# A change to a kernel

A Trainium2 kernel in raw Bass. Each change is traced through the code before it is run; then its result is given, and at the end why.

## The inputs

From the reference program:

~~~python
kernel_name = 'mk_xattn_ffn_d1_seqx_r2_6088c4'
~~~

The reference program's inputs, by name, type and shape:

~~~text
x: float32 [2, 2048, 512]
ctx_1024: float32 [2, 128, 512]
mask_Bx1xSxS2_fk0: float32 [2, 1, 2048, 128]
L0_xattn_wq_w: float32 [512, 512]
L0_xattn_wq_b: float32 [512]
L0_xattn_wk_w: float32 [512, 512]
L0_xattn_wk_b: float32 [512]
L0_xattn_wv_w: float32 [512, 512]
L0_xattn_wv_b: float32 [512]
L0_xattn_wo_w: float32 [512, 512]
L0_xattn_wo_b: float32 [512]
L0_ffn_w_freq_real: float32 [512, 512]
L0_ffn_w_freq_imag: float32 [512, 512]
L0_ffn_bias: float32 [512]
~~~

## The kernel

This version passes the check below. Parts that the changes do not touch are left out, as marked.

~~~python
from contextlib import ExitStack
import concourse.bass as bass
from concourse import mybir
ALU = mybir.AluOpType
ACT = mybir.ActivationFunctionType
AX = mybir.AxisListType
F32 = mybir.dt.float32
F32R = mybir.dt.float32r
F16 = mybir.dt.float16
D = 512
NB = 2
S = 2048
KEYS = 128
CH = 256
NC = NB * S // CH
NS = 4 * NC
V0, V1 = 2, NS + 16
NEG = 1e9
MASK_SCALE = 1e-9 / 32.0 ** 0.5 / 8.0
EPS = 1e-5
NX = 7
NM = 4
NT = 2
NZ = 3
NO = 8
SQ = 8.0
SO = 16.0
def plan():
    fills, slots, held = [], {}, []
    lead = [("W1", 0), ("CT", 0), ("CT", 1), ("K", 0), ("ST", 0), ("Q", 0, 0), ("Q", 0, 1), ("S", 0),
            ("W1", 1), ("Q", 0, 2), ("S", 1), ("K", 1), ("Q", 0, 3), ("ST", 1), ("Q", 1, 0), ("S", 2),
            ("Q", 1, 1), ("Q", 1, 2), ("Q", 1, 3)]
    front = []
    for f in lead:
        if f[0] == "S":
            front += [("S", f[1], 0), ("S", f[1], 1)]
        else:
            front.append(("G", len(fills)))
            fills.append(f)
    early = {
        2: [("V", 0), ("ST", 2)], 3: [("V", 1)],
        4: [("U", 0)], 5: [("U", 1)], 6: [("U", 2)], 7: [("U", 3)],
        8: [("M", 0)], 9: [("M", 1)], 10: [("M", 2)], 11: [("M", 3)],
    }
    queries = {2: [(2, 0), (2, 1)], 3: [(2, 2)], 4: [(2, 3), (3, 0)], 5: [(3, 1)], 6: [(3, 2), (3, 3)]}
    for v in range(V0, V1):
        c, r = divmod(v, 4)
        mid = {
            0: [("WO", c - 2, 0)],
            1: [("WO", c - 2, 1)],
            2: [("FF", c - 3, 0)],
            3: [("FF", c - 3, 1)],
        }[r]
        mid = [f for f in mid if 0 <= f[1] < NC] + early.get(v, [])
        late = [("Q",) + f for f in queries.get(v, [divmod(v + 9, 4)]) if f[0] < NC]
        base = len(fills)
        fills += mid + late
        mids = list(range(base, base + len(mid)))
        lates = list(range(base + len(mid), len(fills)))
        items = []
        if 0 <= v - 2 < NS:
            items += [("PT", v - 2, 0), ("PT", v - 2, 1)]
        items += [("G", n) for n in mids]
        if 0 <= v + 1 < NS:
            items += [("S", v + 1, 0), ("S", v + 1, 1)]
        if 0 <= v - 3 < NS:
            items += [("PV", v - 3)]
        items += [("G", n) for n in lates]
        slots[v] = (items, held, mids)
        held = lates
    return fills, front, slots
def stats_slot(c, t):
    return 3 + t if c == 4 else 4 * (c - 4) + 2 + t
def small_slot(c):
    return 2 if c == 3 else 4 * (c - 3)
def hi_slot(c):
    return 3 if c == 3 else 5 if c == 4 else 4 * (c - 3)
def lo_slot(c):
    return 3 if c == 3 else 4 * (c - 3) + 2
def bo_slot(c):
    return c + 5 if c < 5 else 4 * (c - 3) + 3
def build(nc, x, xt, ctx_in, mask, wq, bq, wk, bk, wv, bv, wo, bo, lparts, tables, bf, eye, sums, pick, out):
    fills, front, slots = plan()
    at = {f: n for n, f in enumerate(fills)}
    with ExitStack() as stack:
        def sem(name):
            return stack.enter_context(nc.semaphore(name))
        base = 16512
        top = nc.sbuf_usable_end
        stack.enter_context(nc.sbuf_tensor("arena", [128, (top - base) // 4 - 16], F32))
        pos = [base]
        def sb(name, shape, dt, where=None):
            n = 2 if dt == F16 else 4
            for s in shape[1:]:
                n *= s
            n = (n + 31) // 32 * 32
            a = pos[0] if where is None else where
            if where is None:
                pos[0] += n
            assert a + n <= top, (name, a + n, top)
            return nc.alloc_sbuf_tensor_at(name, shape, dt, offset=a), a
        xs, _ = sb("xs", [128, NX, 2, D], F32)
        xtr, _ = sb("xtr", [128, NT, 4, CH], F32)
# ... lines 104 to 117 left out
        ks, _ = sb("ks", [128, 4, 4, NB, KEYS], F16)
        vs, _ = sb("vs", [128, NB, D], F32)
        ident, _ = sb("ident", [128, 128], F32)
        ms, _ = sb("ms", [128, NM, 2, KEYS], F32)
        zs, _ = sb("zs", [128, NZ, 2, 4, KEYS], F32)
        pt, a_pt = sb("pt", [128, 2, 4, CH], F32)
        rec, a_rec = sb("rec", [128, 2, CH], F32)
        rzb, _ = sb("rzb", [128, 2, 8, 32], F32)
        cn, a_cn = sb("cn", [128, 2, CH], F32)
        ch, a_ch = sb("ch", [128, 2, 4, CH], F16)
        cl, a_cl = sb("cl", [128, 2, 4, CH], F16)
# ... lines 129 to 175 left out
        bank = [stack.enter_context(nc.psum_tensor(f"bank{i}", [128, 512], F32)) for i in range(8)]
        A, PB, CX, G = bank[0:2], bank[2:4], bank[4], bank[5:8]
# ... lines 178 to 189 left out
        g_done, sc_done, pt_done, pv_done = (sem(n) for n in ("g_done", "sc_done", "pt_done", "pv_done"))
        g_hi, ex_done, pt_copied, ch_done = (sem(n) for n in ("g_hi", "ex_done", "pt_copied", "ch_done"))
        w_hi, w_sc, rc_done = sem("w_hi"), sem("w_sc"), sem("rc_done")
        h1_done, h2_done, st_done, wz_hi = (sem(n) for n in ("h1_done", "h2_done", "st_done", "wz_hi"))
        g_free, tt_done, eq_done, mn_done = (sem(n) for n in ("g_free", "tt_done", "eq_done", "mn_done"))
        rz_done, cn_done, s1_done, a1_done, s2_done, a2_done, w_lo = (
            sem(n) for n in ("rz_done", "cn_done", "s1_done", "a1_done", "s2_done", "a2_done", "w_lo"))
        u_done, wz_lo, l0_done, m_hi, m_lo, b_zero, l2_done, l_hi, o_lo = (sem(n) for n in ("u_done", "wz_lo", "l0_done", "m_hi", "m_lo", "b_zero", "l2_done", "l_hi", "o_lo"))
        p_l1, p_l2, p_zero = (sem(n) for n in ("p_l1", "p_l2", "p_zero"))
        p_const, p_ms, p_nb, p_cl, p_st, p_xb, p_r2, p_x1b, p_sm, l_done, p_rz = (
            sem(n) for n in ("p_const", "p_ms", "p_nb", "p_cl", "p_st", "p_xb", "p_r2", "p_x1b", "p_sm", "l_done", "p_rz"))
# ... lines 201 to 204 left out
        def tile_of(c, t):
            return 2 * c + t
# ... lines 207 to 209 left out
        def w_view(w):
            return w.rearrange("(k p) n -> p k n", p=128)
        def stack_head(eng, c, j):
            for k, src in enumerate((qh, ql, qh)):
                eng.dma_start(qs[c % 2][32 * k:32 * k + 32, :, j, :],
                              src[32 * j:32 * j + 32, c % 2, :, :]).then_inc(d_q[c % 2], 16)
        def stack_k(eng, between):
            for k in range(3):
                if k == 2:
                    eng.wait_ge(g_free, at["K", 1] + 1)
                else:
                    eng.wait_ge(g_hi, hi_count[at["K", 1]])
                src = kl if k == 2 else kh
                for j in range(4):
                    eng.dma_start(ks[32 * k:32 * k + 32, :, j, :, :],
                                  src[32 * j:32 * j + 32, :, :, :]).then_inc(d_ks, 16)
                between[k]()
        def row(v):
            return v.rearrange("(o n) -> o n", o=1).broadcast_to([128, D])
        block = stack.enter_context(nc.Block())
        @block.sync
        def _(sp):
            def load_x(c):
                if c >= NX:
                    sp.wait_ge(g_free, at["WO", c - NX, 1] + 1)
                sp.dma_start(xs[:, c % NX], x_d[:, c]).then_inc(d_x[c % NX], 16)
            def load_xt(c):
                if c == NT:
                    sp.wait_ge(l0_done, 1)
                elif c > NT:
                    sp.wait_ge(p_l1, c - NT)
                sp.dma_start(xtr[:, c % NT], xt[:, c]).then_inc(d_xt[c % NT], 16)
            def load_mask(c):
                if c >= NM:
                    sp.wait_ge(tt_done, 2 * (4 * (c - NM) + 3) + 2)
                sp.dma_start(ms[:, c % NM], m_d[:, c]).then_inc(d_m[c % NM], 16)
            def stack_q(c):
                sp.wait_ge(g_free, at["Q", c, 3] + 1)
                if c >= 2:
                    sp.wait_ge(sc_done, 2 * (4 * (c - 2) + 3) + 2)
                for j in range(4):
                    stack_head(sp, c, j)
            def turn_x1n(c, t):
                n = tile_of(c, t)
                if c == NC - 1:
                    sp.wait_ge(g_done, at["Q", c, 3] + 1)
                    sp.wait_ge(h2_done, n + 1)
                    sp.dma_start_transpose(lasth[:, t], x1nh[:, t]).then_inc(d_t2[t], 16)
                    sp.wait_ge(l2_done, t + 1)
                    sp.dma_start_transpose(lastl[:, t], x1nl[:, t]).then_inc(d_t2[t], 16)
                    return
                sp.wait_ge(p_l2, n + 1)
                if c >= 1:
                    sp.wait_ge(g_done, at["FF", c - 1, t] + 1)
                for src, dst in ((x1nh, x1h), (x1nl, x1l)):
                    sp.dma_start_transpose(dst[:, t], src[:, t]).then_inc(d_t2[t], 16)
            def store(c, t):
                n = tile_of(c, t)
                sp.wait_ge(g_free, at["FF", c, t] + 1)
                sp.dma_start(o_d[:, n], x1[:, n % NO, :]).then_inc(d_o[n % NO], 16)
            def load_parts(i):
                sp.dma_start(lp[:, 4 * i:4 * i + 4, :], lparts[:, 4 * i:4 * i + 4, :]).then_inc(d_lp[i], 16)
            def load_half(dst, w, i, done):
                n = slice(256 * i, 256 * i + 256)
                sp.dma_start(dst[:, :, n], w_view(w)[:, :, n]).then_inc(done[i], 16)
            load_half(wqs, wq, 0, d_wq)
            load_x(0)
            load_xt(0)
            sp.dma_start(ident[:], eye).then_inc(d_eye, 16)
            sp.dma_start(cxs[:], ctx_in.rearrange("b k d -> k b d")).then_inc(d_cx, 16)
            load_half(wks, wk, 0, d_wk)
# ... lines 281 to 304 left out
            for v in range(V0, V1):
                c, r = divmod(v, 4)
                if v == 5:
                    stack_q(2)
                if r == 0 and 0 <= c - 3 < NC - 1:
                    turn_x1n(c - 3, 1)
                if r == 0 and 3 <= c + 2 < NC:
                    load_mask(c + 2)
                if r == 0 and 0 <= c - 4 < NC:
                    store(c - 4, 1)
                if r == 0 and 5 <= c + 4 < NC:
                    load_xt(c + 4)
                if r == 3 and 0 <= c - 2 < NC - 1:
                    turn_x1n(c - 2, 0)
                if r in (1, 2) and c - 2 == NC - 1:
                    turn_x1n(c - 2, r - 1)
                if r == 3 and 5 <= c + 5 < NC:
                    load_x(c + 5)
                if r == 3 and 0 <= c - 3 < NC:
                    store(c - 3, 0)
                if r == 3 and 3 <= c + 2 < NC:
                    stack_q(c + 2)
            for i in range(NO):
                sp.wait_ge(d_o[i], 16 * len(range(i, 2 * NC, NO)))
        @block.tensor
        def _(pe):
            def split_mm(o, pairs):
                mm = []
                for (h, l), (m, n) in pairs:
                    mm += [(h, m), (h, n), (l, m)]
                for i, (a, b) in enumerate(mm):
                    last = pe.matmul(o, a, b, start=(i == 0), stop=(i == len(mm) - 1))
                return last
            def full_mm(o, pairs, first=True):
                for i, (a, b) in enumerate(pairs):
                    last = pe.matmul(o, a, b, start=(first and i == 0), stop=(i == len(pairs) - 1))
                return last
            def stat_rows(o, c):
                pe.wait_ge(p_st, c + 1)
                for t in range(2):
                    last = pe.transpose(o[:, 256 + 128 * t:384 + 128 * t], stok[:, c % 2, t], ident[:])
                return last
            def fill(n):
                kind, c, *rest = fills[n]
                f = rest[0] if rest else 0
                o = G[n % 3]
                if n >= 3:
                    pe.wait_ge(g_free, n - 2)
                if kind == "CT":
                    if c == 0:
                        pe.wait_ge(d_eye, 16)
                        pe.wait_ge(d_cx, 16)
                    for k in range(4):
                        last = pe.transpose(o[:, 128 * k:128 * k + 128], cxs[:, c, 128 * k:128 * k + 128], ident[:])
                elif kind == "K":
                    pe.wait_ge(d_wk[c], 16)
                    pe.wait_ge(g_free, at["CT", 1] + 1)
                    for i in range(2):
                        g = 128 * (2 * c + i)
                        last = full_mm(o[:, 256 * i:256 * i + 256],
                                       [(wks[:, k, g:g + 128], cxt[:, k]) for k in range(4)])
                elif kind == "W1":
                    n1 = slice(256 * c, 256 * c + 256)
                    if c == 0:
                        pe.wait_ge(d_sel, 3 * 16)
                    pe.matmul(o[:, 0:256], selb[:], bqb[:, n1], start=True, stop=False)
                    pe.wait_ge(w_lo, c + 1)
                    last = full_mm(o[:, 0:256], [(selh[:], w[:, k, n1]) for w in (wqh, wql) for k in range(4)], False)
                elif kind == "ST":
                    last = stat_rows(o, c)
                elif kind == "V":
                    pe.wait_ge(d_wv, 16)
                    last = full_mm(o[:], [(cxt[:, k, c, :], wvs[:, k, :]) for k in range(4)])
                elif kind == "U":
                    pe.wait_ge(l_done if c < 2 else l_hi, 6)
                    pe.wait_ge(d_tb, 16)
                    u, dt = divmod(c, 2)
                    for k in range(2):
                        pairs = []
                        for part in range(2):
                            lhs = lp[:, 4 * (2 * u + part), 256 * k + 128 * dt:256 * k + 128 * dt + 128]
                            pairs.append((lhs, tb[:, 2 * part + k, :]))
                        last = full_mm(o[:, 256 * k:256 * k + 256], pairs)
                elif kind == "M":
                    pe.wait_ge(g_free, at["U", 3] + 1)
                    for k in range(2):
                        last = full_mm(o[:, 256 * k:256 * k + 256],
                                       [(us[:, p, 128 * c:128 * c + 128], tb[:, p, :]) for p in (k, 2 + k)])
                elif kind == "Q":
                    pe.wait_ge(w_lo, f // 2 + 1)
                    if c == 0:
                        pe.wait_ge(l0_done, 1)
                    else:
                        pe.wait_ge(p_l1, c)
                    g = slice(128 * f, 128 * f + 128)
                    mm = []
                    for k in range(4):
                        mm += [(wqh[:, k, g], xth[:, c % 2, k]), (wql[:, k, g], xth[:, c % 2, k]),
                               (wqh[:, k, g], xtl[:, c % 2, k])]
                    for i, (a, b) in enumerate(mm):
                        pe.matmul(o[:, 0:256], a, b, start=(i == 0), stop=False)
                    pe.wait_ge(wz_lo, f // 2 + 1)
                    pe.wait_ge(st_done, c + 1)
                    last = pe.matmul(o[:, 0:256], wz[:, g], srow[:, c % 2], start=False, stop=True)
                    if f == 2 and 3 <= c + 1 < NC:
                        last = stat_rows(o, c + 1)
                elif kind == "WO":
                    pe.wait_ge(o_lo, 2)
                    pe.wait_ge(ch_done, 4 * c + 4)
                    pe.wait_ge(p_cl, 4 * c + 4)
                    g = slice(128 * f, 128 * f + 128)
                    last = split_mm(o[:], [((ch[:, c % 2, k, g], cl[:, c % 2, k, g]), (woh[:, k, :], wol[:, k, :]))
                                           for k in range(4)])
                elif kind == "FF":
                    pe.wait_ge(m_lo, 4)
                    pe.wait_ge(d_t2[f], 32 * (c + 1))
                    h, l = (lasth, lastl) if c == NC - 1 else (x1h, x1l)
                    last = split_mm(o[:], [((h[:, f, k, :], l[:, f, k, :]), (mh[:, k, :], ml[:, k, :]))
                                           for k in range(4)])
                last.then_inc(g_done, 1)
            def scores(s, t):
                n = 2 * s + t
                c, g = divmod(s, 4)
                if n >= 2:
                    pe.wait_ge(tt_done, n - 1)
                if c == 0:
                    pe.wait_ge(kb_hi, 4 * (g // 2 + 1))
                    pe.wait_ge(kb_lo, 4 * (g // 2 + 1))
                    pe.wait_ge(g_free, at["Q", 0, g] + 1)
                    tok = slice(128 * t, 128 * t + 128)
                    for j in range(4):
                        last = full_mm(A[n % 2][:, 128 * j:128 * j + 128],
                                       [(qh[:, 0, g, tok], kbd[:, 0, g, j, :]), (ql[:, 0, g, tok], kbd[:, 0, g, j, :]),
                                        (qh[:, 0, g, tok], kbd[:, 1, g, j, :])])
                    last.then_inc(sc_done, 1)
                    return
                if s == 4:
                    pe.wait_ge(d_ks, 12 * 16)
                if g == 0:
                    pe.wait_ge(d_q[c % 2], 12 * 16 * ((c + 1) // 2))
                for j in range(4):
                    last = pe.matmul(A[n % 2][:, 128 * j:128 * j + 128], qs[c % 2][0:96, g, j, 128 * t:128 * t + 128],
                                     ks[0:96, g, j, c // (NC // NB), :], start=True, stop=True)
                last.then_inc(sc_done, 1)
            def turn(s, f):
                n = 2 * s + f
                pe.wait_ge(ex_done, s + 1)
                if n >= 2:
                    pe.wait_ge(pt_copied, n - 1)
                for i in range(2):
                    for t in range(2):
                        a = 256 * i + 128 * t
                        last = pe.transpose(PB[f][:, a:a + 128], zs[:, s % NZ, t, 2 * f + i, :], ident[:])
                last.then_inc(pt_done, 1)
            def weigh(s):
                c, g = divmod(s, 4)
                b = c // (NC // NB)
                pe.wait_ge(pt_copied, 2 * s + 2)
                if s >= 1:
                    pe.wait_ge(cn_done, s)
                else:
                    pe.wait_ge(g_free, at["V", 0] + 1)
                pe.wait_ge(p_rz, s + 1)
                for t in range(2):
                    pe.transpose(CX[:, 256 + 128 * t:384 + 128 * t],
                                 rzb[:, s % 2, 4 * t:4 * t + 4, :], ident[:])
                for j in range(4):
                    h = 32 * (4 * g + j)
                    last = pe.matmul(CX[32 * j:32 * j + 32, 0:256], vs[:, b, h:h + 32],
                                     pt[:, s % 2, j, :], start=True, stop=True)
                last.then_inc(pv_done, 1)
            def zeros(count):
                for i in range(count):
                    pe.matmul(CX[:, 0:256], qh[:, 1, 0, 0:128], qh[:, 1, 1, :], start=True, stop=True)
            pe.wait_ge(p_zero, 3)
            zeros(28)
            for item in front + [i for v in range(V0, V1) for i in slots[v][0]]:
                if item[0] == "S":
                    scores(*item[1:])
                elif item[0] == "G":
                    if fills[item[1]] == ("K", 0):
                        zeros(10)
                    fill(item[1])
                elif item[0] == "PT":
                    turn(*item[1:])
                else:
                    weigh(item[1])
        @block.scalar
        def _(act):
            def stat_copy(src, c):
                if c == 0:
                    act.wait_ge(p_zero, 3)
                return act.copy(srow[0:64, c % 2], src[0:64, 256:512])
            def hi(n):
                kind, c, *rest = fills[n]
                if kind == "ST":
                    act.wait_ge(g_done, n + 1)
                    stat_copy(G[n % 3], c).then_inc(st_done, 1)
                if n not in hi_count:
                    return
                f = rest[0] if rest else 0
                src = G[n % 3]
                act.wait_ge(g_done, n + 1)
                if kind in ("U", "M"):
                    if c >= 2 or kind == "M":
                        act.wait_ge(g_free, (at[kind, c - 2] if c >= 2 else at["U", c + 2]) + 1)
                    last = act.copy(od[:, c % 2], src[:, 256:512])
                elif kind == "K":
                    if c == 0:
                        act.wait_ge(d_b, 16)
                    for i in range(2):
                        g = 2 * c + i
                        last = act.activation(kh[:, g].rearrange("p b k -> p (b k)"), src[:, 256 * i:256 * i + 256],
                                              ACT.Identity, bias=bkc[:, g:g + 1])
                elif kind == "W1":
                    last = act.copy(wz[:, 256 * c:256 * c + 256], src[:, 0:256])
                elif kind == "Q":
                    if f == 2 and 3 <= c + 1 < NC:
                        stat_copy(src, c + 1).then_inc(st_done, 1)
                    if f == 0 and c == 2:
                        act.wait_ge(sc_done, 8)
                    if f == 0 and c >= 3:
                        act.wait_ge(d_q[c % 2], 12 * 16 * ((c - 1) // 2))
                    last = act.copy(qh[:, c % 2, f, :], src[:, 0:256])
                last.then_inc(g_hi, 1)
            def high_m(c):
                act.wait_ge(g_free, at["M", c] + 1)
                act.activation(mh[:, c, :], mf[:], ACT.Identity, scale=SO / D).then_inc(m_hi, 1)
            def split_hi(c):
                act.wait_ge(d_xt[c % NT], 16 * (c // NT + 1))
                if c >= 2:
                    act.wait_ge(g_done, at["Q", c - 2, 3] + 1)
                act.copy(xth[:, c % 2], xtr[:, c % NT]).then_inc(h1_done, 1)
            def norm_hi2(c, t):
                n = tile_of(c, t)
                act.wait_ge(g_free, at["WO", c, t] + 1)
                if c >= 1:
                    act.wait_ge(d_t2[t], 32 * c)
                act.copy(x1nh[:, t], x1[:, n % NO, :]).then_inc(h2_done, 1)
            def exps(s, t):
                if t == 0:
                    act.wait_ge(p_nb, s + 1)
                for j in range(4):
                    z = zs[:, s % NZ, t, j, :]
                    i = 4 * t + j
                    last = act.activation(z, z, ACT.Exp, bias=nbias[:, s % 4, i:i + 1], scale=-NEG,
                                          accum_out=zsum[:, s % 4, i:i + 1])
                if t == 1:
                    last.then_inc(ex_done, 1)
            def copy_pt(s, f):
                act.wait_ge(pt_done, 2 * s + f + 1)
                if f == 0 and s >= 2:
                    act.wait_ge(pv_done, s - 1)
                act.copy(pt[:, s % 2, 2 * f:2 * f + 2, :], PB[f][:]).then_inc(pt_copied, 1)
            def copy_rec(s):
                act.wait_ge(pv_done, s + 1)
                act.copy(rec[:, s % 2, :], CX[:, 256:512]).then_inc(rc_done, 1)
            def ctx_hi(s):
                c, g = divmod(s, 4)
                act.wait_ge(cn_done, s + 1)
                if g == 0 and c >= 2:
                    act.wait_ge(g_done, at["WO", c - 2, 1] + 1)
                act.copy(ch[:, c % 2, g, :], cn[:, s % 2, :]).then_inc(ch_done, 1)
            act.dma_start(bkc[:], bk).then_inc(d_b, 16)
            act.dma_start(selh[:], sums).then_inc(d_sel, 16)
            act.dma_start(selb[:], pick).then_inc(d_sel, 16)
            act.wait_ge(b_zero, 1)
            act.dma_start(bqb[0:1, :], bq.rearrange("(o n) -> o n", o=1)).then_inc(d_sel, 16)
            def high_q(i):
                n = slice(256 * i, 256 * i + 256)
                act.wait_ge(d_wq[i], 16)
                act.activation(wqh[:, :, n], wqs[:, :, n], ACT.Identity, scale=SQ).then_inc(w_hi, 1)
# ... lines 577 to 579 left out
            hi(at["K", 0])
            hi(at["ST", 0])
            high_q(1)
            hi(at["Q", 0, 0])
# ... lines 584 to 590 left out
            hi(at["Q", 0, 3])
            hi(at["ST", 1])
            split_hi(2)
            hi(at["Q", 1, 0])
# ... lines 595 to 599 left out
            for v in range(V0, V1):
                c, r = divmod(v, 4)
                held, mids = slots[v][1:]
                if 0 <= v - 4 < NS:
                    copy_rec(v - 4)
                if 2 <= v - 1 < NS:
                    exps(v - 1, 0)
                if 0 <= v - 2 < NS:
                    copy_pt(v - 2, 0)
                    copy_pt(v - 2, 1)
                if v == 2:
                    act.wait_ge(d_wo, 16)
                    act.activation(wos[:], wos[:], ACT.Identity, scale=SO).then_inc(w_sc, 1)
                    act.wait_ge(w_sc, 1)
                    act.copy(woh[:], wos[:]).then_inc(w_hi, 1)
                if 2 <= v - 1 < NS:
                    exps(v - 1, 1)
                if 0 <= v - 4 < NS:
                    ctx_hi(v - 4)
                if 0 <= v - 9 < 4:
                    high_m(v - 9)
                for n in held + mids:
                    hi(n)
                if r == 1 and 0 <= c - 2 < NC:
                    norm_hi2(c - 2, 0)
                if r == 2 and 0 <= c - 2 < NC:
                    norm_hi2(c - 2, 1)
                for a in range(3, NC):
# ... lines 628 to 630 left out
        def _(dve):
            def lo(n):
                kind, c, *rest = fills[n]
                f = rest[0] if rest else 0
                src = G[n % 3]
                if n in hi_count:
                    dve.wait_ge(g_hi, hi_count[n])
                elif kind == "ST":
                    dve.wait_ge(st_done, c + 1)
                else:
                    dve.wait_ge(g_done, n + 1)
                if kind == "CT":
                    last = dve.tensor_copy(cxt[:, :, c], src[:].rearrange("p (k n) -> p k n", k=4))
                elif kind == "V":
                    dve.wait_ge(d_bv, 16)
                    last = dve.tensor_tensor(vs[:, c, :], src[:], bvb[:], ALU.add)
                elif kind == "U":
                    dve.wait_ge(o_lo, 2)
                    dve.bn_stats(stu[:], src[:, 0:256]).then_inc(u_done, 1)
                    dve.wait_ge(u_done, 2 * c + 1)
                    dve.bn_aggr(agu[:], stu[:]).then_inc(u_done, 1)
                    dve.wait_ge(u_done, 2 * c + 2)
                    for i, o in enumerate((ALU.add, ALU.subtract)):
                        last = dve.scalar_tensor_tensor(out=us[:, c, 256 * i:256 * i + 256], in0=src[:, 0:256],
                                                        scalar=agu[:, 0:1], in1=od[:, c % 2], op0=ALU.subtract, op1=o)
                elif kind == "M":
                    if c >= 1:
                        dve.wait_ge(m_lo, c)
                    for i, o in enumerate((ALU.add, ALU.subtract)):
                        last = dve.tensor_tensor(mf[:, 256 * i:256 * i + 256], src[:, 0:256], od[:, c % 2], o)
                elif kind == "K":
                    for i in range(2):
                        g = 2 * c + i
                        last = dve.scalar_tensor_tensor(
                            out=kl[:, g].rearrange("p b k -> p (b k)"), in0=src[:, 256 * i:256 * i + 256],
                            scalar=bkc[:, g:g + 1], in1=kh[:, g].rearrange("p b k -> p (b k)"),
                            op0=ALU.add, op1=ALU.subtract)
                elif kind == "W1":
                    z = wz[32:64, 256 * c:256 * c + 256]
                    dve.tensor_tensor(z, src[32:64, 0:256], z, ALU.subtract).then_inc(wz_lo, 1)
                    dve.wait_ge(wz_lo, c + 1)
                    dve.engine_nop().then_inc(g_free, 1)
                    return
                elif kind == "ST":
                    dve.engine_nop().then_inc(g_free, 1)
                    return
                elif kind == "Q":
                    last = dve.tensor_tensor(ql[:, c % 2, f, :], src[:, 0:256], qh[:, c % 2, f, :], ALU.subtract)
                elif kind == "WO":
                    n1 = tile_of(c, f)
                    dve.wait_ge(p_xb, n1 + 1)
                    if n1 >= NO:
                        dve.wait_ge(d_o[n1 % NO], 16 * (n1 // NO))
                    last = dve.scalar_tensor_tensor(out=x1[:, n1 % NO, :], in0=src[:], scalar=1.0 / SO,
                                                    in1=xs[:, c % NX, f, :], op0=ALU.mult, op1=ALU.add)
                elif kind == "FF":
                    n1 = tile_of(c, f)
                    dve.wait_ge(p_x1b, n1 + 1)
                    last = dve.scalar_tensor_tensor(out=x1[:, n1 % NO, :], in0=src[:], scalar=rs2[:, n1 % NO:n1 % NO + 1],
                                                    in1=x1[:, n1 % NO, :], op0=ALU.mult, op1=ALU.add)
                last.then_inc(g_free, 1)
            def low_m(c):
                dve.wait_ge(m_hi, c + 1)
                dve.scalar_tensor_tensor(out=ml[:, c, :], in0=mf[:], scalar=SO / D, in1=mh[:, c, :],
                                         op0=ALU.mult, op1=ALU.subtract).then_inc(m_lo, 1)
            def mask_mul(s, t):
                n = 2 * s + t
                c = s // 4
                dve.wait_ge(sc_done, n + 1)
                dve.wait_ge(p_ms, c + 1)
                if t == 0 and s >= NZ:
                    dve.wait_ge(pt_done, 2 * (s - NZ) + 2)
                dve.tensor_tensor(zs[:, s % NZ, t], A[n % 2][:].rearrange("p (h k) -> p h k", h=4),
                                  ms[:, c % NM, t, :].unsqueeze(1).broadcast_to([128, 4, KEYS]),
                                  ALU.mult).then_inc(tt_done, 1)
            def zero_to_neg(s):
                z = zs[:, s % NZ].rearrange("p t h k -> p (t h k)")
                dve.wait_ge(tt_done, 2 * s + 2)
                dve.scalar_tensor_tensor(out=z, in0=z, scalar=0.0, in1=z, op0=ALU.is_equal,
                                         op1=ALU.subtract).then_inc(eq_done, 1)
            def least(s):
                dve.wait_ge(eq_done, s + 1)
                dve.tensor_reduce(nmin[:, s % 4, :], zs[:, s % NZ].rearrange("p t h k -> p (t h) k"),
                                  AX.X, ALU.min).then_inc(mn_done, 1)
            def recip(s):
                dve.wait_ge(ex_done, s + 1)
                dve.reciprocal(rz[:, s % 4, :], zsum[:, s % 4, :]).then_inc(rz_done, 1)
            def ctx_norm(s):
                dve.wait_ge(rc_done, s + 1)
                if s >= 2:
                    dve.wait_ge(p_cl, s - 1)
                dve.tensor_tensor(cn[:, s % 2, :], CX[:, 0:256], rec[:, s % 2, :], ALU.mult).then_inc(cn_done, 1)
            def split_lo0():
                dve.wait_ge(h1_done, 1)
                dve.tensor_tensor(xtl[:, 0], xtr[:, 0], xth[:, 0], ALU.subtract).then_inc(l0_done, 1)
            def stats1(c, t):
                n = tile_of(c, t)
                if t == 0:
                    dve.wait_ge(d_x[c % NX], 16 * (c // NX + 1))
                    if c >= 2:
                        dve.wait_ge(p_st, c - 1)
                if n >= 2:
                    dve.wait_ge(a1_done, n - 1)
                dve.bn_stats(st1[:, t, :], xs[:, c % NX, t, :]).then_inc(s1_done, 1)
            def mean1(c, t):
                n = tile_of(c, t)
                dve.wait_ge(s1_done, n + 1)
                dve.bn_aggr(ag1[:, c % 2, t, :], st1[:, t, :]).then_inc(a1_done, 1)
            def fold(n):
                q, i = divmod(n, 3)
                o1, o2 = ((ALU.add, ALU.add), (ALU.subtract, ALU.add),
                          (ALU.add, ALU.subtract), (ALU.subtract, ALU.subtract))[q]
                a, b, o = ((0, 1, o1), (2, 3, o1), (0, 2, o2))[i]
                if i == 0:
                    dve.wait_ge(d_lp[q], 16)
                if i == 2:
                    dve.wait_ge(l_hi, n - 6)
                a, b = 4 * q + a, 4 * q + b
                dve.tensor_tensor(lp[:, a, :], lp[:, a, :], lp[:, b, :], o).then_inc(l_hi, 1)
            def last_lo2(t):
                n = tile_of(NC - 1, t)
                dve.wait_ge(h2_done, n + 1)
                dve.tensor_tensor(x1nl[:, t], x1[:, n % NO, :], x1nh[:, t], ALU.subtract).then_inc(l2_done, 1)
            def moments(c):
                for stats in (stats1, mean1):
                    for t in range(2):
                        stats(c, t)
            def spread_k(h):
                dve.wait_ge(p_kz, 1)
                dve.wait_ge(g_free, at["K", h] + 1)
                for j in range(4):
                    q = slice(32 * j, 32 * j + 32)
                    dve.tensor_copy(kbd[q, 1, 2 * h:2 * h + 2, j, :], kl[q, 2 * h:2 * h + 2, 0, :]).then_inc(kb_lo, 1)
            def stats2(c, t):
                n = tile_of(c, t)
                dve.wait_ge(g_free, at["WO", c, t] + 1)
                if n >= 2:
                    dve.wait_ge(p_r2, n - 1)
                dve.bn_stats(st2[:, t, :], x1[:, n % NO, :]).then_inc(s2_done, 1)
            def mean2(c, t):
                n = tile_of(c, t)
                dve.wait_ge(s2_done, n + 1)
                dve.bn_aggr(ag2[:, t, :], st2[:, t, :]).then_inc(a2_done, 1)
            def low_q(i):
                n = slice(256 * i, 256 * i + 256)
                dve.wait_ge(w_hi, i + 1)
                dve.scalar_tensor_tensor(out=wql[:, :, n], in0=wqs[:, :, n], scalar=SQ, in1=wqh[:, :, n],
                                         op0=ALU.mult, op1=ALU.subtract).then_inc(w_lo, 1)
            dve.memset(bqb[:], 0.0).then_inc(b_zero, 1)
            low_q(0)
# ... lines 781 to 787 left out
            spread_k(0)
            lo(at["ST", 0])
            lo(at["Q", 0, 0])
            lo(at["Q", 0, 1])
# ... lines 792 to 805 left out
            lo(at["Q", 0, 3])
            lo(at["ST", 1])
            moments(3)
            lo(at["Q", 1, 0])
# ... lines 810 to 812 left out
            for v in range(V0, V1):
# ... lines 814 to 818 left out
                if 0 <= v < NS:
                    zero_to_neg(v)
                if 0 <= v - 4 < NS:
                    ctx_norm(v - 4)
                if 0 <= v < NS:
                    least(v)
                if 0 <= v - 9 < 4:
                    low_m(v - 9)
                for n in held + mids:
                    lo(n)
                tasks = []
                tasks += [(stats1, mean1, a, t) for a in range(4, NC) for t in range(2) if stats_slot(a, t) == v]
                if r == 0 and 0 <= c - 2 < NC:
                    tasks.append((stats2, mean2, c - 2, 0))
                if r == 1 and 0 <= c - 2 < NC:
                    tasks.append((stats2, mean2, c - 2, 1))
                for stats, _, *ct in tasks:
                    stats(*ct)
                if 0 <= v - 2 < NS:
                    recip(v - 2)
                for _, mean, *ct in tasks:
                    mean(*ct)
                if c - 2 == NC - 1 and r < 2:
                    last_lo2(r)
                if v in (3, 4):
# ... lines 844 to 846 left out
        def _(pool):
            small = [0]
            def step(ins):
                small[0] += 1
                ins.then_inc(p_sm, 1)
                pool.wait_ge(p_sm, small[0])
            def stat_cols(c):
# ... lines 854 to 861 left out
                if c >= 2:
                    pool.wait_ge(st_done, c - 1)
                z = stok[:, c % 2, :, 0:64].rearrange("p t (u w) -> p t u w", u=2)[:, :, :, 0:2]
                step(pool.tensor_copy(z, h16[:].unsqueeze(2).broadcast_to([128, 2, 2, 2])))
                pool.tensor_tensor(stok[:, c % 2, :, 2:4], a, h16[:], ALU.subtract).then_inc(p_st, 1)
            def split_lo(c):
                pool.wait_ge(h1_done, c + 1)
                pool.tensor_tensor(xtl[:, c % 2], xtr[:, c % NT], xth[:, c % 2], ALU.subtract).then_inc(p_l1, 1)
            def add_bo(c, t):
                if c == 0 and t == 0:
                    pool.wait_ge(d_bb, 2 * 16)
                pool.wait_ge(a1_done, 2 * c + t + 1)
                z = xs[:, c % NX, t, :]
                pool.tensor_tensor(z, z, bob[:], ALU.add).then_inc(p_xb, 1)
            def rstd2(c, t):
                n = tile_of(c, t)
                pool.wait_ge(a2_done, n + 1)
                step(pool.tensor_scalar(ve2[:, t:t + 1], ag2[:, t, 1:2], EPS, SO * SO, ALU.add, ALU.mult))
                if n >= NO:
                    pool.wait_ge(g_free, at["FF", (n - NO) // 2, t] + 1)
                pool.tensor_tensor(rs2[:, n % NO:n % NO + 1], ve2[:, t:t + 1], half[:, 0, 0:1], ALU.pow).then_inc(p_r2, 1)
            def norm_lo2(c, t):
                n = tile_of(c, t)
                pool.wait_ge(h2_done, n + 1)
                pool.tensor_tensor(x1nl[:, t], x1[:, n % NO, :], x1nh[:, t], ALU.subtract).then_inc(p_l2, 1)
            def add_bf(c, t):
                n = tile_of(c, t)
                pool.wait_ge(s2_done, n + 1)
                if c == NC - 1:
                    pool.wait_ge(l2_done, t + 1)
                else:
                    pool.wait_ge(p_l2, n + 1)
                pool.wait_ge(p_r2, n + 1)
                z = x1[:, n % NO, :]
                pool.tensor_tensor(z, z, bfb[:], ALU.add).then_inc(p_x1b, 1)
            def scale_mask(c):
                pool.wait_ge(d_m[c % NM], 16 * (c // NM + 1))
                pool.wait_ge(p_st, c + 1)
                for t in range(2):
                    z = ms[:, c % NM, t]
                    last = pool.tensor_scalar(z, z, rs1[:, c % 4, t:t + 1], MASK_SCALE, ALU.mult, ALU.mult)
                last.then_inc(p_ms, 1)
            def bias(s):
                pool.wait_ge(mn_done, s + 1)
                if s >= 4:
                    pool.wait_ge(ex_done, s - 3)
                pool.tensor_scalar(nbias[:, s % 4, :], nmin[:, s % 4, :], NEG, None, ALU.mult).then_inc(p_nb, 1)
            def spread(s):
                pool.wait_ge(rz_done, s + 1)
                if s >= 2:
                    pool.wait_ge(pv_done, s - 1)
                pool.tensor_copy(rzb[:, s % 2], rz[:, s % 4, :].unsqueeze(2).broadcast_to([128, 8, 32])).then_inc(p_rz, 1)
            def ctx_lo(s):
                c, g = divmod(s, 4)
                pool.wait_ge(ch_done, s + 1)
                pool.tensor_tensor(cl[:, c % 2, g, :], cn[:, s % 2, :], ch[:, c % 2, g, :],
                                   ALU.subtract).then_inc(p_cl, 1)
            def fold(n):
                q, i = divmod(n, 3)
                o1, o2 = ((ALU.add, ALU.add), (ALU.subtract, ALU.add),
                          (ALU.add, ALU.subtract), (ALU.subtract, ALU.subtract))[q]
                a, b, o = ((0, 1, o1), (2, 3, o1), (0, 2, o2))[i]
                if i == 0:
                    pool.wait_ge(d_lp[q], 16)
                if i == 2:
                    pool.wait_ge(l_done, n)
                a, b = 4 * q + a, 4 * q + b
                pool.tensor_tensor(lp[:, a, :], lp[:, a, :], lp[:, b, :], o).then_inc(l_done, 1)
            def last_lo2(t):
                n = tile_of(NC - 1, t)
                pool.wait_ge(h2_done, n + 1)
                pool.tensor_tensor(x1nl[:, t], x1[:, n % NO, :], x1nh[:, t], ALU.subtract).then_inc(l2_done, 1)
            def low_o():
                pool.wait_ge(w_hi, 3)
                for i in range(2):
                    k = slice(2 * i, 2 * i + 2)
                    pool.tensor_tensor(wol[:, k], wos[:, k], woh[:, k], ALU.subtract).then_inc(o_lo, 1)
            def spread_k(h):
                pool.wait_ge(g_hi, hi_count[at["K", h]])
                for j in range(4):
                    q = slice(32 * j, 32 * j + 32)
                    pool.tensor_copy(kbd[q, 0, 2 * h:2 * h + 2, j, :],
                                     kh[q, 2 * h:2 * h + 2, 0, :]).then_inc(kb_hi, 1)
                    pool.wait_ge(kb_hi, 4 * h + j + 1)
# ... lines 946 to 973 left out
            for v in range(V0, V1):
                c, r = divmod(v, 4)
                if 0 <= v - 3 < NS:
                    spread(v - 3)
                for a in range(5, NC):
                    if small_slot(a) == v:
                        stat_cols(a)
                if r == 1 and 0 <= c - 3 < NC:
                    add_bf(c - 3, 0)
                    add_bf(c - 3, 1)
                if r == 1 and 0 <= c - 2 < NC:
                    rstd2(c - 2, 0)
                if r == 2 and 0 <= c - 2 < NC:
                    rstd2(c - 2, 1)
                if r == 2 and 0 <= c - 2 < NC - 1:
                    norm_lo2(c - 2, 0)
                if r == 3 and 0 <= c - 2 < NC - 1:
                    norm_lo2(c - 2, 1)
                if 0 <= v < NS:
                    bias(v)
                if 0 <= v - 4 < NS:
                    ctx_lo(v - 4)
                for a in (3, 4):
                    if small_slot(a) == v:
                        stat_cols(a)
                for a in range(NC):
                    if bo_slot(a) == v:
                        add_bo(a, 0)
                        add_bo(a, 1)
                if r == 0 and 2 <= c + 1 < NC:
                    scale_mask(c + 1)
                for a in range(3, NC):
# ... lines 1006 to 1009 left out
def frequencies():
    import numpy as np
    return np.concatenate([np.arange(0, D // 2, 2), np.arange(1, D // 2, 2)])
# ... lines 1013 to 1018 left out
    def four(m):
        return [m[np.ix_(p, p)].copy(), m[np.ix_(q, p)].copy(), m[np.ix_(p, q)].copy(), m[np.ix_(q, q)].copy()]
# ... lines 1021 to 1034 left out
def select_rows():
    import numpy as np
    sums, pick = np.zeros((128, 128), np.float16), np.zeros((128, 128), np.float32)
    sums[:, [0, 2, 32]] = -1.0
    pick[0, [1, 3, 33]] = SQ
    return sums, pick
def dft_tables():
    import numpy as np
    n = D // 2
    kj = np.outer(frequencies(), np.arange(n)) % D
    c, s = np.cos(2 * np.pi * kj / D), np.sin(2 * np.pi * kj / D)
    c[0] = 0.5
    s[0] = 1.0 - 2.0 * (np.arange(n) % 2)
    t = np.concatenate([c, s]).astype(np.float32).reshape(4, 128, n).transpose(1, 0, 2)
    return np.ascontiguousarray(t)
def kernel(x, ctx_1024, mask_Bx1xSxS2_fk0, L0_xattn_wq_w, L0_xattn_wq_b, L0_xattn_wk_w, L0_xattn_wk_b,
# ... lines 1051 to 1066 left out
    args = [nc.dram_tensor(n, a.shape, mybir.dt.from_np(a.dtype), kind="ExternalInput").ap()
            for n, a in arrays.items()]
    args.append(nc.dram_tensor("out_0", (NB, S, D), F32, kind="ExternalOutput").ap())
# ... lines 1070 to 1073 left out
~~~

## The check

Each version is built for the chip and then run in the instruction-level simulator with its race detector on. The run must end, and the outputs must be finite and agree with the reference within bounds. A version can fail by a data race, a semaphore race, a deadlock, NaN or inf, wrong values, a read of memory that it has not written, or a refusal by the build. The simulator fills memory that was never written with NaN and refuses most reads of bytes that still belong to an earlier tile. The race detector takes semaphore waits and drains, with what follows from them, as order. Queue order serves between TensorE's matmuls and transposes, except in the row-tile case below; on another engine it does not order a compute instruction's write after an earlier compute instruction's read, whatever the distance. It also counts as data races, when nothing orders them, two engines on one PSUM bank and 32-partition quadrant, reads included; two matmuls from different row tiles of one tiling mode into one bank and quadrant; and two Pool instructions in which different Q7 cores both read or both write the same 16 partitions, the cores being counted from each operand's start partition. A wait on an engine's compute instruction covers its earlier compute instructions. Most reads of SBUF or PSUM bytes last written under another tensor's name are refused, padding included.

## Change 1, to the kernel above

~~~diff
--- before.py
+++ after.py
@@ -26,7 +26,7 @@
 SQ = 8.0
 SO = 16.0
 def plan():
-    fills, slots, held = [], {}, []
+    fills, slots, held, turned = [], {}, [], {}
     lead = [("W1", 0), ("CT", 0), ("CT", 1), ("K", 0), ("ST", 0), ("Q", 0, 0), ("Q", 0, 1), ("S", 0),
             ("W1", 1), ("Q", 0, 2), ("S", 1), ("K", 1), ("Q", 0, 3), ("ST", 1), ("Q", 1, 0), ("S", 2),
             ("Q", 1, 1), ("Q", 1, 2), ("Q", 1, 3)]
@@ -52,23 +52,32 @@
             3: [("FF", c - 3, 1)],
         }[r]
         mid = [f for f in mid if 0 <= f[1] < NC] + early.get(v, [])
-        late = [("Q",) + f for f in queries.get(v, [divmod(v + 9, 4)]) if f[0] < NC]
+        late = []
+        for f in queries.get(v, [divmod(v + 9, 4)]):
+            if f[1] == 2 and 3 <= f[0] + 1 < NC:
+                late.append(("ST", f[0] + 1))
+            if f[0] < NC:
+                late.append(("Q",) + f)
+        if 0 <= v - 3 < NS and not late:
+            late.append(("R", v - 3))
         base = len(fills)
         fills += mid + late
         mids = list(range(base, base + len(mid)))
         lates = list(range(base + len(mid), len(fills)))
+        if 0 <= v - 3 < NS:
+            turned[v - 3] = len(fills) - 1
         items = []
+        if v % 2 == 0 and 0 <= v - 4 < NS:
+            items += [("PV", v - 4), ("PV", v - 3)]
         if 0 <= v - 2 < NS:
             items += [("PT", v - 2, 0), ("PT", v - 2, 1)]
         items += [("G", n) for n in mids]
         if 0 <= v + 1 < NS:
             items += [("S", v + 1, 0), ("S", v + 1, 1)]
-        if 0 <= v - 3 < NS:
-            items += [("PV", v - 3)]
         items += [("G", n) for n in lates]
         slots[v] = (items, held, mids)
         held = lates
-    return fills, front, slots
+    return fills, front, slots, turned
 def stats_slot(c, t):
     return 3 + t if c == 4 else 4 * (c - 4) + 2 + t
 def small_slot(c):
@@ -80,7 +89,7 @@
 def bo_slot(c):
     return c + 5 if c < 5 else 4 * (c - 3) + 3
 def build(nc, x, xt, ctx_in, mask, wq, bq, wk, bk, wv, bv, wo, bo, lparts, tables, bf, eye, sums, pick, out):
-    fills, front, slots = plan()
+    fills, front, slots, turned = plan()
     at = {f: n for n, f in enumerate(fills)}
     with ExitStack() as stack:
         def sem(name):
@@ -344,6 +353,12 @@
                 for t in range(2):
                     last = pe.transpose(o[:, 256 + 128 * t:384 + 128 * t], stok[:, c % 2, t], ident[:])
                 return last
+            step_of = {n: s for s, n in turned.items()}
+            def turn_rz(o, s):
+                pe.wait_ge(p_rz, s + 1)
+                for t in range(2):
+                    last = pe.transpose(o[:, 256 + 128 * t:384 + 128 * t], rzb[:, s % 2, 4 * t:4 * t + 4, :], ident[:])
+                return last
             def fill(n):
                 kind, c, *rest = fills[n]
                 f = rest[0] if rest else 0
@@ -406,8 +421,6 @@
                     pe.wait_ge(wz_lo, f // 2 + 1)
                     pe.wait_ge(st_done, c + 1)
                     last = pe.matmul(o[:, 0:256], wz[:, g], srow[:, c % 2], start=False, stop=True)
-                    if f == 2 and 3 <= c + 1 < NC:
-                        last = stat_rows(o, c + 1)
                 elif kind == "WO":
                     pe.wait_ge(o_lo, 2)
                     pe.wait_ge(ch_done, 4 * c + 4)
@@ -421,6 +434,8 @@
                     h, l = (lasth, lastl) if c == NC - 1 else (x1h, x1l)
                     last = split_mm(o[:], [((h[:, f, k, :], l[:, f, k, :]), (mh[:, k, :], ml[:, k, :]))
                                            for k in range(4)])
+                if n in step_of:
+                    last = turn_rz(o, step_of[n])
                 last.then_inc(g_done, 1)
             def scores(s, t):
                 n = 2 * s + t
@@ -460,17 +475,14 @@
                 c, g = divmod(s, 4)
                 b = c // (NC // NB)
                 pe.wait_ge(pt_copied, 2 * s + 2)
-                if s >= 1:
-                    pe.wait_ge(cn_done, s)
+                if s >= 2:
+                    pe.wait_ge(cn_done, s - 1)
                 else:
                     pe.wait_ge(g_free, at["V", 0] + 1)
-                pe.wait_ge(p_rz, s + 1)
-                for t in range(2):
-                    pe.transpose(CX[:, 256 + 128 * t:384 + 128 * t],
-                                 rzb[:, s % 2, 4 * t:4 * t + 4, :], ident[:])
+                o = slice(256 * (s % 2), 256 * (s % 2) + 256)
                 for j in range(4):
                     h = 32 * (4 * g + j)
-                    last = pe.matmul(CX[32 * j:32 * j + 32, 0:256], vs[:, b, h:h + 32],
+                    last = pe.matmul(CX[32 * j:32 * j + 32, o], vs[:, b, h:h + 32],
                                      pt[:, s % 2, j, :], start=True, stop=True)
                 last.then_inc(pv_done, 1)
             def zeros(count):
@@ -519,8 +531,6 @@
                 elif kind == "W1":
                     last = act.copy(wz[:, 256 * c:256 * c + 256], src[:, 0:256])
                 elif kind == "Q":
-                    if f == 2 and 3 <= c + 1 < NC:
-                        stat_copy(src, c + 1).then_inc(st_done, 1)
                     if f == 0 and c == 2:
                         act.wait_ge(sc_done, 8)
                     if f == 0 and c >= 3:
@@ -557,8 +567,10 @@
                     act.wait_ge(pv_done, s - 1)
                 act.copy(pt[:, s % 2, 2 * f:2 * f + 2, :], PB[f][:]).then_inc(pt_copied, 1)
             def copy_rec(s):
-                act.wait_ge(pv_done, s + 1)
-                act.copy(rec[:, s % 2, :], CX[:, 256:512]).then_inc(rc_done, 1)
+                act.wait_ge(g_done, turned[s] + 1)
+                if s >= 2:
+                    act.wait_ge(cn_done, s - 1)
+                act.copy(rec[:, s % 2, :], G[turned[s] % 3][:, 256:512]).then_inc(rc_done, 1)
             def ctx_hi(s):
                 c, g = divmod(s, 4)
                 act.wait_ge(cn_done, s + 1)
@@ -671,7 +683,7 @@
                     dve.wait_ge(wz_lo, c + 1)
                     dve.engine_nop().then_inc(g_free, 1)
                     return
-                elif kind == "ST":
+                elif kind in ("ST", "R"):
                     dve.engine_nop().then_inc(g_free, 1)
                     return
                 elif kind == "Q":
@@ -717,9 +729,10 @@
                 dve.reciprocal(rz[:, s % 4, :], zsum[:, s % 4, :]).then_inc(rz_done, 1)
             def ctx_norm(s):
                 dve.wait_ge(rc_done, s + 1)
+                dve.wait_ge(pv_done, s + 1)
                 if s >= 2:
                     dve.wait_ge(p_cl, s - 1)
-                dve.tensor_tensor(cn[:, s % 2, :], CX[:, 0:256], rec[:, s % 2, :], ALU.mult).then_inc(cn_done, 1)
+                dve.tensor_tensor(cn[:, s % 2, :], CX[:, 256 * (s % 2):256 * (s % 2) + 256], rec[:, s % 2, :], ALU.mult).then_inc(cn_done, 1)
             def split_lo0():
                 dve.wait_ge(h1_done, 1)
                 dve.tensor_tensor(xtl[:, 0], xtr[:, 0], xth[:, 0], ALU.subtract).then_inc(l0_done, 1)
@@ -909,7 +922,7 @@
             def spread(s):
                 pool.wait_ge(rz_done, s + 1)
                 if s >= 2:
-                    pool.wait_ge(pv_done, s - 1)
+                    pool.wait_ge(g_done, turned[s - 2] + 1)
                 pool.tensor_copy(rzb[:, s % 2], rz[:, s % 4, :].unsqueeze(2).broadcast_to([128, 8, 32])).then_inc(p_rz, 1)
             def ctx_lo(s):
                 c, g = divmod(s, 4)
~~~

### Trace

1. The hunks in order.
   - `plan()`: `turned` is added. "ST" becomes its own fill ahead of Q(c,2), and "R" fills appear where a slot has no late fill. For even v, "PV" v-4 and v-3 go to the slot's front.
   - `build`: unpacks `turned`.
   - PE: `turn_rz` is added (columns 256:512 of a G bank, reads `rzb`, waits `p_rz`), and the `stat_rows` tail of Q is removed. `fill` calls `turn_rz` before the `g_done` increment.
   - `weigh`: `cn_done` s becomes s-1 (for s >= 2), the `p_rz` wait and the transposes go, and the CX half is s%2.
   - ACT: `stat_copy` in Q is removed. `copy_rec` reads G and waits `g_done` and `cn_done`.
   - DVE: `lo` treats R as ST. `ctx_norm` gains `pv_done` s+1 and reads CX half s%2.
   - Pool: `spread` waits `g_done` for `turned[s-2]`.

2. Fills and numbering by hand. V0 = 2, NC = 2*2048/256 = 16, NS = 64.
   - v=2: mids V0, ST2; lates Q(2,0), Q(2,1).
   - v=3: mid V1; lates ST3, Q(2,2), so turned[0] is Q(2,2).
   - v=4: mid U0; lates Q(2,3), Q(3,0); turned[1] is Q(3,0).
   - v=6: mid U2; lates ST4, Q(3,2), Q(3,3); turned[3] is Q(3,3).
   - The last queries come at v+9 = 63, v=54. From v=55 the late list is `("R", v - 3)` up to v=66, step 63.
   - So turned[s] is always a late fill, and its `lo` falls in DVE slot s+4.

3. Is every ST still issued exactly once? `lead` gives ST0 and ST1, `early` gives ST2, and Q(c,2) gives c+1 for c = 2..14, hence 3..15. ST3 on PE slot 3 waits `p_st` 4, and `small_slot(3)` = 2. ST4 on PE slot 6 uses `small_slot(4)` = 4. `srow[:, (c+1) % 2]` was last read by Q(c-1,3), earlier on PE than ST(c+1), and ACT waits `g_done` of that ST fill. This closes. The building of `hi_count` is left out, so whether it handles kind "R" by kind cannot be told.

4. Can a G bank be reused before `copy_rec` has read columns 256:512? The next write in that bank waits `pe.wait_ge(g_free, n - 2)`, hence `lo` of turned[s]. That `lo` is in `held` of DVE slot s+4, after `ctx_norm(s)`, which waited `rc_done` s+1. For s=0: Q(2,2) is released in slot 4 after `ctx_norm(0)`. The R nop also stands behind that `rc_done` wait. The same order keeps the DVE read of Q's columns 0:256 off the ACT read of the bank. Closed by `dve.wait_ge(rc_done, s + 1)`.

5. `rzb` and `rec`. `turn_rz(o, 0)` waits `p_rz` 1. `spread(2)` overwrites `rzb[:, 0]` after `g_done` passes turned[0]; closed. `copy_rec(2)` overwrites `rec[:, 0]` after `cn_done` 1, that is, after `ctx_norm(0)`; closed. The transposes put fp32 into a PSUM bank, 256 columns at 256:512, inside 2 KiB. `rzb` is a [128, 4, 32] slice, the operand form that the old code gave to the same instruction, so the operand stays legal.

6. Is there a cycle?
   - PE slot 4 starts with weigh(0), which waits `pt_copied` 2, and weigh(1), which waits `pt_copied` 4. `copy_pt(1, ·)` is in ACT slot 3.
   - Q(2,2) in PE slot 3 needs `spread(0)` (Pool slot 3), `recip(0)` (DVE slot 2) and `exps(0)`, all earlier work.
   - Middle, v=20: weigh(16) waits `cn_done` 15, and weigh(17) waits `cn_done` 16, whose last is `ctx_norm(15)` in DVE slot 19. That needs `copy_rec(15)` and turned[15] in PE slot 18.
   - `copy_pt(18, 0)` waits `pv_done` 17, the first item of PE slot 20.
   - Last, v=66: weigh(62) and weigh(63) precede R(63). `ctx_norm(63)` is in slot 67 and waits `pv_done` 64. No cycle shows.

7. The two CX halves. `CX` is `bank[4]`, [128, 512] F32. Columns 0:256 and 256:512 lie in one 2 KiB bank, and every `weigh` writes all four quadrants. The Trainium skill's PSUM page says a collision goes by bank and 32-partition quadrant, disjoint columns included. So may PE write one half while DVE reads the other?

8. The pair (0, 1) in slot 4.
   - PE: weigh(0) ends with `last.then_inc(pv_done, 1)`, value 1. weigh(1) then waits only `pt_copied` 4 and `g_free` past V0, and writes columns 256:512.
   - DVE: `ctx_norm(0)` waits `rc_done` 1 and `pv_done` 1, then reads CX columns 0:256.
   - Does `rc_done` 1 imply weigh(1)? `copy_rec(0)` waits `g_done` of Q(2,2), in PE slot 3, before both weighs. It does not.
   - Does the rest of DVE slot 4 imply it? `zero_to_neg(4)` waits `tt_done` 10, which rests on `scores(4, ·)`, issued in PE slot 3. It does not either. DVE lines 814 to 818 are left out; nothing printed there adds an order.
   - In the other direction, `pt_copied` 4 comes from ACT slot 3, before `copy_rec(0)` in ACT slot 4, so weigh(1) does not follow `ctx_norm(0)`.

   The PE write and the DVE read are therefore unordered on one bank and the same quadrants.

9. Is that special to the first pair? For weigh(17), the wait is `cn_done` 16, which covers `ctx_norm(0)` to `ctx_norm(15)`. `ctx_norm(16)` starts on `pv_done` 17, exactly when weigh(16) ends and weigh(17) begins. The last pair is the same: weigh(63) waits `cn_done` 62, and `ctx_norm(62)` waits `pv_done` 63. The old `cn_done` s wait, which held weigh(s) until `ctx_norm(s-1)` was over, is the one that closed this, and it went. All 32 pairs are open.

10. The step across pairs, weigh(2) against `ctx_norm(1)`: `cn_done` 1 covers only `ctx_norm(0)`. Fills in PE slots 4 and 5 wait `g_free` for earlier fills, and Q(3,0), the last late fill of slot 4, is released in DVE slot 5 after `ctx_norm(1)`. Fills of slot 5 are U1 and Q(3,1), numbered one and two after Q(3,0), and they wait only for fills two and one before it. Slot 6 issues weigh(2) before its own fills. This order is not given by those waits either, so it is a second possible conflict of the same kind.

11. Values if the overlap does no harm: each step uses its own half, and each matmul has `start=True, stop=True`, so a bit clear in the other half hurts no finished sum. The arithmetic stands.

12. Weighing: no deadlock, space or operand fault shows, and the G, `rzb` and `rec` hand-offs close. The fault met first is in slot 4, weigh(1) writing CX on TensorE against `ctx_norm(0)` reading it on VectorE, with no wait between them. It recurs in every pair. The forecast is a data race of the PSUM bank kind.

Verdict before the run: it fails with a data race (chance of passing: 5 in 100).

### Result

The version failed with a data race.

~~~text
PsumBankConflict: PSUM bank conflict (core 0): DVE READ(bank4) and the earlier PE WRITE(bank4) both use PSUM bank 4, partitions 0-31, and nothing orders them: the earlier instruction is PE instruction #366 and engine DVE is only synchronized with PE instructions through #365.
Prior Instruction I-1142 :  PE Matmult wait:S[g_free]>=17 out=[dt.float32@bank4_set+256:[[512, 32], [1, 256]]] in=[dt.float32@pt_69_set+1024:[[2048, 128], [1, 256]], dt.float32@vs_65_set+128:[[1024, 128], [1, 32]]] start_tensor_calc=True stop_tensor_calc=True tile_size=(128, 32) tile_position=(0, 0) 
Current Instruction I-6898 : DVE TensorTensor wait:S[pv_done]>=1 out=[dt.float32@cn_72_set:[[512, 128], [1, 256]]] in=[dt.float32@bank4_set:[[512, 128], [1, 256]], dt.float32@rec_70_set:[[512, 128], [1, 256]]] op=AluOpType.mult  update:S[cn_done]++1
~~~

## Trying a fix

Step 8 found this: PE #366 is `weigh(1)`'s first matmul, at bank4+256, and `ctx_norm(0)`'s `pv_done` 1 covers PE only through #365. Each norm must wait for its pair's two weighs, and each new pair for all earlier norms, which also closes step 10.

~~~diff
--- before.py
+++ after.py
@@ -477,5 +477,5 @@
                 pe.wait_ge(pt_copied, 2 * s + 2)
                 if s >= 2:
-                    pe.wait_ge(cn_done, s - 1)
+                    pe.wait_ge(cn_done, s - s % 2)
                 else:
                     pe.wait_ge(g_free, at["V", 0] + 1)
@@ -730,5 +730,5 @@
             def ctx_norm(s):
                 dve.wait_ge(rc_done, s + 1)
-                dve.wait_ge(pv_done, s + 1)
+                dve.wait_ge(pv_done, s - s % 2 + 2)
                 if s >= 2:
                     dve.wait_ge(p_cl, s - 1)
~~~

`ctx_norm(0)` waits `pv_done` 2 and `weigh(2)` waits `cn_done` 2, so PE writes and DVE reads of bank 4 alternate by pairs. Both weighs open one PE slot and need copies from earlier ACT slots; the preceding norm stands one DVE slot back, so no cycle shows. The last pair reaches `pv_done` 64. The risk left is a hand-off hidden behind the first fault or in left-out lines; the printed `G`, `rec` and `rzb` waits close. Chance of passing: 86 in 100.

The patched version passed the check.

The run confirms that the two waits together pass in the simulator; neither hunk was tested alone, and the patched version was not run on a chip. The patch cures the fault and keeps the pairs, halves and `G` transposes. It gives up the overlap of `ctx_norm(s)`, s even, with `weigh(s + 1)`. "Each norm must wait for its pair's two weighs" is too strong: a wait on `cn_done` s in `weigh(s)` would also separate them. The words "which also closes step 10" are wrong for step 10's example, which the changed kernel already ordered, as the hindsight shows; for later pairs the new `cn_done` wait does matter.

## Why change 1 failed

The deciding rule is on the Trainium skill's PSUM page: engines must be kept apart by bank and 32-partition quadrant, disjoint columns included. Before the change, `weigh(s)` waited `cn_done` >= s, which held it until `ctx_norm(s-1)` had ended.

A chip would be harmed where the two overlap: the page measures `PSUM_COLLISION` and wrong data in colliding reads. This kernel on a chip: not run.

The trace in hindsight. The forecast was right, for the real cause. Steps 7 and 8 decided it, and they hold. Recounted: `at["V", 0]` is 16, matching the message's `g_free` >= 17, and there are 32 pairs. Step 3 left the `hi_count` handling of "R" open and step 8 the left-out DVE lines; the message settles the latter for this pair, the patched version the former in the simulator. Step 10 is false for its example, `weigh(2)` against `ctx_norm(1)`. Q(3,1) in PE slot 5 waits until Q(2,3) is released, and Q(2,3) is a late fill of slot 4, so DVE releases it in slot 5, after `ctx_norm(1)`; `weigh(2)` follows Q(3,1) on PE. The kind of gap is real further on: before `weigh(8)`, Q(5,0) in PE slot 11 waits only for M2, released in DVE slot 10, while `ctx_norm(7)` is in DVE slot 11, and no printed wait seen orders that pair. The message does not name it, and in the patched version `weigh(8)` waits `cn_done` 8.

To carry over. When a PSUM accumulator is double-buffered by column halves and its waits are loosened, check whether both halves lie in one bank and share a 32-partition quadrant. If they do, check that a wait, or what follows from waits, puts every access by one engine before or after every access by another, the other half's included.
